# A change to a kernel

A Trainium2 kernel in raw Bass. Each change is traced through the code before it is run; then its result is given, and at the end why.

## The inputs

From the reference program:

~~~python
kernel_name = 'mk_metaformer_d1_conv_nhwc512_r4_15d77f'
_drawn_inputs = setup_inputs
def setup_inputs(seed: int=0):
    np.random.seed(seed)
    _w = jnp.asarray
    def _rec_inputs():
        import jax
        import jax.numpy as jnp
        _gk = jax.random.key(seed)
        x = -0.000125 + 0.9999 * jax.random.normal(jax.random.fold_in(_gk, 1), (16, 16, 16, 128), jnp.float32)
        return x
    x = _rec_inputs()
    def _L0_conv_setup():
        import jax, jax.numpy as jnp
        import numpy as np
        GROUPS = 8
        STRIDES = (1, 1)
        DILATION = (1, 1)
        key = jax.random.key(seed)
        k1, k2, k3 = jax.random.split(key, 3)
        inputs = jax.random.normal(k1, (16, 16, 16, 128), dtype=jnp.float32)
        kernel = jax.random.normal(k2, (3, 3, 128 // GROUPS, 128), dtype=jnp.float32) * 0.05
        bias = jax.random.normal(k3, (128,), dtype=jnp.float32) * 0.05
        return {'inputs': inputs, 'kernel': kernel, 'bias': bias}
    _L0_conv_all = _L0_conv_setup()
    _L0_conv_in = {k: v for k, v in _L0_conv_all.items() if k in ('kernel', 'bias')}
    del _L0_conv_all
    def _L0_ffn_setup():
        import jax, jax.numpy as jnp
        import numpy as np
        B, S, D, H, E, K = (2, 512, 128, 256, 8, 2)
        def _moe(x, router_w, w_gate, w_up, w_down):
            bsz, seq, d = x.shape
            flat = x.reshape(-1, d)
            logits = flat @ router_w.T
            topk_vals, topk_idx = jax.lax.top_k(logits, K)
            topk_w = jax.nn.softmax(topk_vals, axis=-1)
            s = flat.shape[0]
            dense_w = jnp.zeros((s, E), dtype=flat.dtype).at[jnp.arange(s)[:, None], topk_idx].add(topk_w)
            g = jnp.einsum('sd,edh->esh', flat, w_gate)
            u = jnp.einsum('sd,edh->esh', flat, w_up)
            y = jnp.einsum('esh,ehd->esd', jax.nn.silu(g) * u, w_down)
            out = jnp.einsum('esd,se->sd', y, dense_w)
            return out.reshape(bsz, seq, d)
        key = jax.random.key(seed)
        k1, k2, k3, k4, k5 = jax.random.split(key, 5)
        return {'x': jax.random.normal(k1, (B, S, D), dtype=jnp.float32), 'router_w': jax.random.normal(k2, (E, D), dtype=jnp.float32) * D ** (-0.5), 'w_gate': jax.random.normal(k3, (E, D, H), dtype=jnp.float32) * D ** (-0.5), 'w_up': jax.random.normal(k4, (E, D, H), dtype=jnp.float32) * D ** (-0.5), 'w_down': jax.random.normal(k5, (E, H, D), dtype=jnp.float32) * H ** (-0.5)}
    _L0_ffn_all = _L0_ffn_setup()
    _L0_ffn_in = {k: v for k, v in _L0_ffn_all.items() if k in ('router_w', 'w_gate', 'w_up', 'w_down')}
    del _L0_ffn_all
    return {'x': x, 'L0_conv_kernel': _L0_conv_in['kernel'], 'L0_conv_bias': _L0_conv_in['bias'], 'L0_ffn_router_w': _L0_ffn_in['router_w'], 'L0_ffn_w_gate': _L0_ffn_in['w_gate'], 'L0_ffn_w_up': _L0_ffn_in['w_up'], 'L0_ffn_w_down': _L0_ffn_in['w_down']}
def setup_inputs(seed=0):
    import zlib
    import numpy as np
    out = dict(_drawn_inputs(seed))
    spreads = {}
    factors = {}
    for name, (base, spread) in spreads.items():
        noise = np.random.default_rng([zlib.crc32(name.encode()), seed]).standard_normal(out[name].shape)
        drawn = base * np.exp(spread * noise) if base else spread * noise
        out[name] = jnp.asarray(drawn.astype(out[name].dtype))
    for name, factor in factors.items():
        out[name] = (out[name] * factor).astype(out[name].dtype)
    return out
~~~

## The kernel

This version passes the check below. Parts that the changes do not touch are left out, as marked.

~~~python
from contextlib import ExitStack
import numpy as np
import concourse.bass as bass
from concourse import mybir
ALU = mybir.AluOpType
ACT = mybir.ActivationFunctionType
AX = mybir.AxisListType
F32 = mybir.dt.float32
F32R = mybir.dt.float32r
BF16 = mybir.dt.bfloat16
U32 = mybir.dt.uint32
I32 = mybir.dt.int32
P = 128
IMG, HH, WW = 2, 16, 16
PAIRS = HH // 2
N = IMG * HH * WW
TT = N // P
CHUNKS = 8
TOK = CHUNKS * N
E = 8
H = 256
GROUPS = 8
GC = P // GROUPS
CH = 2
HC = P // CH
HG = GROUPS // CH
BANDS = 2 * 3
EPS_CONV, EPS_FFN = 1e-6, 1e-5
BATCHES = [(0, 1), (1, 2), (2, 4), (4, 6), (6, 8)]
SETS = [(0, 3), (3, 5)]
LAST = len(BATCHES) - 1
SET_OF_BATCH = [g for g, (b0, b1) in enumerate(SETS) for _ in range(b0, b1)]
BATCH_OF = [b for b, (c0, c1) in enumerate(BATCHES) for _ in range(c0, c1)]
BATCH_AT = {c1 - 1: b for b, (c0, c1) in enumerate(BATCHES)}
SET_CHUNKS = [(BATCHES[b0][0], BATCHES[b1 - 1][1]) for b0, b1 in SETS]
BT = 2 * TT
NT = [(c1 - c0) * TT for c0, c1 in SET_CHUNKS]
GOFF = [c0 * N for c0, c1 in SET_CHUNKS]
CAP = [nt * P + P for nt in NT]
TILES = [2 * nt + E - 1 for nt in NT]
SLOTS = [(t + 1) // 2 for t in TILES]
FIRST = [sum(SLOTS[:g]) for g in range(len(SETS))]
UNITS = sum(SLOTS)
SET_OF_UNIT = [g for g, s in enumerate(SLOTS) for _ in range(s)]
COUNT = [min(2, TILES[g] - 2 * (u - FIRST[g])) for u, g in enumerate(SET_OF_UNIT)]
X_GROUPS = [(0, 1), (1, 2), (2, 4), (4, 6), (6, 8)]
POOL_GROUPS, POOL_BATCHES = 3, 1
CENTRE_STEP = 3
DVE_PADS = 2
ROW = P + 3
ID, WEIGHT, RSTD = P, P + 1, P + 2
WROW = 2 * 2 * H + 2 * P
RING = 8
YB = 8
NOWHERE = 1 << 20
PIECE = 4
MAGIC = 1597463007.0
NEWTON_STEPS = 10
def metaformer_moe(nc, x_rows, x_cols, conv_k, conv_b, router, gate_up_w, down_w, out):
    zs = [nc.dram_tensor(f"zs{g}", [E * CAP[g] + P, ROW], F32, kind="Internal").ap() for g in range(len(SETS))]
    yb = nc.dram_tensor("yb", [2 * TOK, P], F32, kind="Internal").ap()
    with ExitStack() as ctx:
        def sb(name, shape, dt=F32):
            return ctx.enter_context(nc.sbuf_tensor(name, shape, dt))
        def sem(name):
            return ctx.enter_context(nc.semaphore(name))
        ident = sb("ident", [P, P])
        centre = sb("centre", [P, P])
        ones, upper = sb("ones", [P, P], BF16), sb("upper", [P, P], BF16)
        iod = sb("iod", [P, BT, E])
        ecap = sb("ecap", [P, len(SETS), E])
        tri = sb("tri", [P, E, E])
        tile_id, tile_row = sb("tile_id", [P, 1]), sb("tile_row", [P, 1])
        neghalf = sb("neghalf", [P, BT])
        half = sb("half", [P, 2])
        nulls = sb("nulls", [P, ROW])
        ck = sb("ck", [P, CH * BANDS * 2, GC])
# ... lines 78 to 83 left out
        ew = spare[:, 0:E * 2 * H].rearrange("p (e c) -> p e c", e=E)
        yt = spare[:, 0:2 * max(NT) * P].rearrange("p (k t c) -> p k t c", k=2, c=P)
        wall = sb("wall", [P, E * WROW], F32R)
        wall3 = wall[:].rearrange("p (e c) -> p e c", e=E)
# ... lines 88 to 95 left out
        ve1, ve2 = sb("ve1", [P, CHUNKS * TT]), sb("ve2", [P, CHUNKS * TT])
        rstd1, rstd2 = sb("rstd1", [P, CHUNKS * TT]), sb("rstd2", [P, CHUNKS * TT])
        nmr1 = sb("nmr1", [P, CHUNKS * TT])
        guess = [sb(f"guess{b}", [P, BT]) for b in range(2)]
        square, scaled = sb("square", [P, BT]), sb("scaled", [P, BT])
        mx, mx2 = sb("mx", [P, BT]), sb("mx2", [P, BT])
        is_top, is_top2 = sb("is_top", [P, BT, E]), sb("is_top2", [P, BT, E])
        score, score2 = sb("score", [P, BT, E]), sb("score2", [P, BT, E])
        best, best2 = sb("best", [P, BT]), sb("best2", [P, BT])
        oh = sb("oh", [P, 2, BT, E])
        rest = sb("rest", [P, BT, E])
        mask = sb("mask", [P, BT + 1, E], BF16)
        held_sum = sb("held_sum", [P, E])
        passed = sb("passed", [P, len(BATCHES), E], BF16)
        gap, gap_n, th = sb("gap", [P, BT]), sb("gap_n", [P, BT]), sb("th", [P, BT])
# ... lines 111 to 127 left out
        def bank(name, cols=N):
            return ctx.enter_context(nc.psum_tensor(name, [P, cols], F32))
        ps_z, ps_y0 = bank("ps_z"), bank("ps_y0")
        ps_gu0, ps_gu1 = bank("ps_gu0", 2 * N), bank("ps_gu1", 2 * N)
        ps_h, ps_y1 = bank("ps_h"), bank("ps_y1")
        ps_x = [ps_z[:], ps_y0[:]]
        ps_conv = [ps_gu0[:, 0:N], ps_gu0[:, N:2 * N]]
        ps_t, ps_w = ps_gu1[:, 0:N], ps_gu1[:, N:2 * N]
        ps_gu = [ps_gu0[:], ps_gu1[:]]
        ps_y = [ps_y0[:], ps_y1[:]]
        def ps_route(b):
# ... lines 139 to 156 left out
        pads_zeroed, neghalf_ready, nulls_ready = sem("pads_zeroed"), sem("neghalf_ready"), sem("nulls_ready")
        iod_ready, upper_ready, ids_ready = sem("iod_ready"), sem("upper_ready"), sem("ids_ready")
        own_ready, ckw_ready = sem("own_ready"), sem("ckw_ready")
        rstd1_warm = sem("rstd1_warm")
        rwT_ready, rwc_ready = sem("rwT_ready"), sem("rwc_ready")
        w_ready_ps, w_hi_ready, w_lo_ready = sem("w_ready_ps"), sem("w_hi_ready"), sem("w_lo_ready")
# ... lines 163 to 167 left out
        t_rows_ready, t_copied, logits_ready = sem("t_rows_ready"), sem("t_copied"), sem("logits_ready")
        bn2_ready, mv2_ready, ve2_ready, rstd2_made, newton_step = (
            sem("bn2_ready"), sem("mv2_ready"), sem("ve2_ready"), sem("rstd2_made"), sem("newton_step"))
        top_step, oh2_ready, mask_ready, rank_ready, slot_step, slots_ready = (
            sem("top_step"), sem("oh2_ready"), sem("mask_ready"), sem("rank_ready"),
            sem("slot_step"), sem("slots_ready"))
        held_summed, passed_ready = sem("held_summed"), sem("passed_ready")
        gap_made, gap_ready, th_ready, w_ready = sem("gap_made"), sem("gap_ready"), sem("th_ready"), sem("w_ready")
# ... lines 176 to 197 left out
        def _(sp):
            def load_x(n):
                sp.dma_start(xt[:, n * TT:(n + 1) * TT, :], x_rows[n]).then_inc(x_loaded[n], 16)
            def load_xc(n):
                sp.dma_start(xc[:, n, :], x_cols[n]).then_inc(xc_loaded[n], 16)
            def load_gate_up(e):
                sp.dma_start(ew[:, e], gate_up_w[:, e]).then_inc(ew_loaded[e], 16)
            load_x(0)
            load_x(1)
            load_x(2)
            load_xc(0)
            load_x(3)
            load_xc(1)
            load_x(4)
            load_xc(2)
            load_x(5)
            for e in range(3):
                load_xc(3 + e)
                load_gate_up(e)
            load_x(6)
            load_x(7)
            load_xc(6)
            load_xc(7)
            for e in range(3, E):
                load_gate_up(e)
            sp.dma_start(wall3[:, :, 4 * H:5 * H].bitcast(F32), down_w).then_inc(down_loaded, 16)
            sp.wait_ge(nulls_ready, 2)
            for g in range(len(SETS)):
# ... lines 226 to 284 left out
        def _(pe):
            def keep_warm(times):
                for _ in range(times):
                    nc.tensor.matmul(ps_y1[:, 0:P], ident[:], ident[:], start=True, stop=True)
            def transpose_x(n):
                pe.wait_ge(xn_ready, n + 1)
                if n >= 2:
                    pe.wait_ge(pad_even, n - 1)
                    pe.wait_ge(pad_odd, n - 1)
                for q in range(TT):
                    last = nc.tensor.transpose(ps_x[n % 2][:, q * P:(q + 1) * P], xn[n % 2][:, q, :], ident[:])
                last.then_inc(xnT_ready, 1)
# ... lines 297 to 310 left out
            def transpose_t(n):
                pe.wait_ge(t_ready, n + 1)
                if n >= 1:
                    pe.wait_ge(t_copied, 2 * n)
                for t in range(TT):
                    last = nc.tensor.transpose(ps_t[:, t * P:(t + 1) * P], xc[:, n, t * P:(t + 1) * P], ident[:])
                last.then_inc(t_rows_ready, 1)
            def logits(n):
                b = BATCH_OF[n]
                if n == BATCHES[b][0] and b >= 2:
                    pe.wait_ge(slots_ready, b - 1)
                    if SET_OF_BATCH[b - 2] < SET_OF_BATCH[b - 1]:
                        pe.wait_ge(table_ready, SET_OF_BATCH[b - 1])
# ... lines 324 to 327 left out
                last.then_inc(logits_ready, 1)
            def centre_weights(e):
                pe.wait_ge(ew_loaded[e], 16)
                if e >= 1:
                    pe.wait_ge(w_lo_ready, e)
                nc.tensor.matmul(ps_w, centre[:], ew[:, e], start=True, stop=True).then_inc(w_ready_ps, 1)
            def rank(b):
                held = (BATCHES[b][1] - BATCHES[b][0]) * TT
                pe.wait_ge(mask_ready, b + 1)
                pe.wait_ge(passed_ready, len(SETS) + b - SET_OF_BATCH[b])
                dst = ranks_of(b)
                nc.tensor.matmul(dst, upper[:], mask[:, BT - held:BT + 1, :], start=True, stop=False)
# ... lines 340 to 346 left out
            def table(g):
                pe.wait_ge(entry_ready, g + 1)
                for c in range(2):
                    last = nc.tensor.matmul(table_of(g)[0:1, c * TILES[g]:(c + 1) * TILES[g]],
                                            entry[0:TILES[g], c:c + 1], ident[0:TILES[g], 0:TILES[g]],
                                            start=True, stop=True)
                last.then_inc(table_ps_ready, 1)
# ... lines 354 to 406 left out
            pe.wait_ge(rw_loaded, 16)
            pe.wait_ge(centre_ready, 2)
            nc.tensor.matmul(ps_h[:, 0:E], centre[:], rwT[:], start=True, stop=True).then_inc(rwT_ready, 1)
            keep_warm(8)
            transpose_x(0)
            keep_warm(4)
            pe.wait_ge(ckw_ready, 1)
            for n in range(CHUNKS):
                conv(n, 0)
                if n >= 1:
                    if n == 1:
                        pe.wait_ge(rwc_ready, 1)
                        pe.wait_ge(upper_ready, 4)
                    logits(n - 1)
                    transpose_t(n - 1)
                if n + 1 < CHUNKS:
                    transpose_x(n + 1)
                e = 2 * (n - CENTRE_STEP)
                if 0 <= e < E:
                    centre_weights(e)
                conv(n, 1)
                if n - 1 in BATCH_AT:
                    rank(BATCH_AT[n - 1])
                if 0 <= e < E:
                    centre_weights(e + 1)
                if n == SET_CHUNKS[0][1] + 1:
                    table(0)
            logits(CHUNKS - 1)
# ... lines 435 to 459 left out
        def _(act):
# ... lines 461 to 472 left out
            def pads(n):
                act.wait_ge(xnT_ready, n + 1)
                if n >= 2:
                    act.wait_ge(conv_ready, CH * (n - 1))
                for rows_of, par in parities[:1 if n < DVE_PADS else 2]:
                    nc.scalar.copy(pad[n % 2][rows_of, :, par:par + PAIRS, 1:1 + WW],
                                   ps_x[n % 2][rows_of, :].rearrange(banded, q=CH * IMG, j=PAIRS)
                                   ).then_inc((pad_even, pad_odd)[par], 1)
            def conv_relu(n, h):
                act.wait_ge(conv_ready, CH * n + h + 1)
                if h == 0 and n >= 2:
                    act.wait_ge(t_ready, n - 1)
                for rows_of, par in parities:
                    last = nc.scalar.activation(
                        relu[n % 2][h * HC:(h + 1) * HC, :].rearrange("p (b k m) -> p b k m", b=IMG, k=2)[:, :, par, :],
                        ps_conv[h][rows_of, 0:N // CH].rearrange("p (b m) -> p b m", b=IMG),
                        ACT.Relu, bias=bias[rows_of, h:h + 1])
                last.then_inc(relu_ready, 1)
            def copy_rows(n):
                act.wait_ge(t_rows_ready, n + 1)
                for k in range(2):
                    nc.scalar.copy(rows[:, k, n * TT:(n + 1) * TT, 0:P], ps_t.rearrange("p (t c) -> p t c", t=TT)
                                   ).then_inc(t_copied, 1)
            def row_scalars(b):
# ... lines 497 to 500 left out
                if b >= 1:
                    act.wait_ge(w_ready, b)
                nc.scalar.activation(th[:], gap_n[:], ACT.Tanh, scale=0.5).then_inc(th_ready, 1)
                act.wait_ge(th_ready, b + 1)
                nc.scalar.activation(rows[:, 0, i, WEIGHT], th[:, 0:c], ACT.Identity, bias=half[:, 0:1],
                                     scale=half[:, 0:1])
                nc.scalar.activation(rows[:, 1, i, WEIGHT], th[:, 0:c], ACT.Identity, bias=half[:, 0:1],
                                     scale=half[:, 1:2]).then_inc(w_ready, 1)
            def weight_heads(e):
                act.wait_ge(w_ready_ps, e + 1)
                nc.scalar.copy(wall3[:, e, 0:2 * H], ps_w).then_inc(w_hi_ready, 1)
            def z_heads(u):
                c = COUNT[u] * P
                act.wait_ge(zT_ready, u + 1)
                if u >= 2:
                    act.wait_ge(gu_ready, u - 1)
                nc.scalar.copy(z_hi[u % 2][:].rearrange("p s c -> p (s c)")[:, 0:c], ps_z[:, 0:c]
                               ).then_inc(z_hi_ready, 1)
# ... lines 519 to 535 left out
            act.dma_start(bias[:], conv_b).then_inc(bias_loaded, 16)
            act.dma_start(rwT[:], router).then_inc(rw_loaded, 16)
            act.wait_ge(neghalf_ready, 3)
            nc.scalar.activation(th[:], neghalf[:], ACT.Silu)
            normalise_x(0)
            act.wait_ge(pads_zeroed, 2)
            pads(0)
            normalise_x(1)
            act.wait_ge(bias_loaded, 16)
            for n in range(CHUNKS + 1):
                e = 2 * (n - CENTRE_STEP)
                if n >= 1:
                    conv_relu(n - 1, 1)
                if 0 <= e - 2 < E:
                    weight_heads(e - 1)
                if n - 2 in BATCH_AT:
                    row_scalars(BATCH_AT[n - 2])
                if 1 <= n < CHUNKS - 1:
                    normalise_x(n + 1)
                if n < CHUNKS:
                    conv_relu(n, 0)
                if n >= 1:
                    copy_rows(n - 1)
                if n + 1 < CHUNKS:
                    pads(n + 1)
                if 0 <= e < E:
                    weight_heads(e)
            row_scalars(LAST)
            z_heads(0)
            for u in range(UNITS + 2):
                if u + 1 < UNITS:
# ... lines 567 to 572 left out
        def _(dve):
# ... lines 574 to 583 left out
            def variance_x(group):
                i = tiles_of(X_GROUPS[group])
                dve.wait_ge(mv1_ready, X_GROUPS[group][1])
                nc.vector.tensor_scalar(ve1[:, i], mv1[:, i, 1], 1.0, EPS_CONV, ALU.mult, ALU.add
                                        ).then_inc(ve1_ready, 1)
# ... lines 589 to 608 left out
            def shift_x(group):
                i = tiles_of(X_GROUPS[group])
                if group < POOL_GROUPS:
                    dve.wait_ge(rstd1_made, group + 1)
                else:
                    dve.wait_ge(ve1_ready, group + 1)
                    inverse_root(ve1[:, i], rstd1[:, i])
                nc.vector.scalar_tensor_tensor(nmr1[:, i], mv1[:, i, 0], -1.0, rstd1[:, i], ALU.mult, ALU.mult
                                               ).then_inc(rstd1_ready, 1)
            def pad_odds(n):
                rows_of, par = parities[1]
                dve.wait_ge(xnT_ready, n + 1)
                nc.vector.tensor_copy(pad[n % 2][rows_of, :, par:par + PAIRS, 1:1 + WW],
                                      ps_x[n % 2][rows_of, :].rearrange(banded, q=CH * IMG, j=PAIRS)
                                      ).then_inc(pad_odd, 1)
            def residual(n):
                dve.wait_ge(relu_ready, CH * (n + 1))
                dve.wait_ge(xc_loaded[n], 16)
                nc.vector.tensor_tensor(xc[:, n, :], relu[n % 2][:], xc[:, n, :], ALU.add).then_inc(t_ready, 1)
# ... lines 628 to 637 left out
            def deviation_t(b):
                i = tiles_of(BATCHES[b])
                dve.wait_ge(mv2_ready, BATCHES[b][1])
                nc.vector.tensor_scalar(ve2[:, i], mv2[:, i, 1], 1.0, EPS_FFN, ALU.mult, ALU.add
                                        ).then_inc(ve2_ready, 1)
                if b >= POOL_BATCHES:
                    dve.wait_ge(ve2_ready, b + 1)
                    inverse_root(ve2[:, i], rstd2[:, i])
            def closes(b):
                return b + 1 == SETS[SET_OF_BATCH[b]][1]
            def over_experts(v, held):
                return v[:, 0:held].rearrange("p (t o) -> p t o", o=1).broadcast_to([P, held, E])
            TOP_STEPS = 10
            def top_two(b):
                s, c = b * TOP_STEPS, (BATCHES[b][1] - BATCHES[b][0]) * TT
                logits = logits_of(b)
                dve.wait_ge(logits_ready, BATCHES[b][1])
                nc.vector.tensor_reduce(mx[:, 0:c], logits, AX.X, ALU.max).then_inc(top_step, 1)
                dve.wait_ge(top_step, s + 1)
                nc.vector.tensor_tensor(is_top[:, 0:c], logits, over_experts(mx, c), ALU.is_equal
                                        ).then_inc(top_step, 1)
                dve.wait_ge(top_step, s + 2)
                nc.vector.tensor_tensor(score[:, 0:c], is_top[:, 0:c], iod[:, 0:c], ALU.mult).then_inc(top_step, 1)
                dve.wait_ge(top_step, s + 3)
                nc.vector.tensor_reduce(best[:, 0:c], score[:, 0:c], AX.X, ALU.max).then_inc(top_step, 1)
                dve.wait_ge(top_step, s + 4)
                nc.vector.tensor_tensor(oh[:, 0, 0:c], iod[:, 0:c], over_experts(best, c), ALU.is_equal
                                        ).then_inc(top_step, 1)
                dve.wait_ge(top_step, s + 5)
                nc.vector.scalar_tensor_tensor(rest[:, 0:c], oh[:, 0, 0:c], -1e30, logits, ALU.mult, ALU.add
                                               ).then_inc(top_step, 1)
                dve.wait_ge(top_step, s + 6)
                nc.vector.tensor_reduce(mx2[:, 0:c], rest[:, 0:c], AX.X, ALU.max).then_inc(top_step, 1)
                dve.wait_ge(top_step, s + 7)
                nc.vector.tensor_tensor(is_top2[:, 0:c], rest[:, 0:c], over_experts(mx2, c), ALU.is_equal
                                        ).then_inc(top_step, 1)
                nc.vector.tensor_tensor(gap[:, 0:c], mx[:, 0:c], mx2[:, 0:c], ALU.subtract).then_inc(gap_made, 1)
                dve.wait_ge(top_step, s + 8)
                nc.vector.tensor_tensor(score2[:, 0:c], is_top2[:, 0:c], iod[:, 0:c], ALU.mult).then_inc(top_step, 1)
                dve.wait_ge(top_step, s + 9)
                nc.vector.tensor_reduce(best2[:, 0:c], score2[:, 0:c], AX.X, ALU.max).then_inc(top_step, 1)
                dve.wait_ge(top_step, s + 10)
                nc.vector.tensor_tensor(oh[:, 1, 0:c], iod[:, 0:c], over_experts(best2, c), ALU.is_equal
                                        ).then_inc(oh2_ready, 1)
                dve.wait_ge(oh2_ready, b + 1)
                if b >= 1:
                    dve.wait_ge(rank_ready, b)
                    dve.wait_ge(held_summed, sum(not closes(a) for a in range(b)))
                nc.vector.tensor_tensor(mask[:, BT - c:BT, :], oh[:, 0, 0:c], oh[:, 1, 0:c], ALU.add
                                        ).then_inc(mask_ready, 1)
            def scale_gap(b):
                c = (BATCHES[b][1] - BATCHES[b][0]) * TT
                dve.wait_ge(gap_made, b + 1)
                if b < POOL_BATCHES:
                    dve.wait_ge(rstd2_made, b + 1)
                if b >= 1:
                    dve.wait_ge(th_ready, b)
                nc.vector.tensor_tensor(gap_n[:, 0:c], gap[:, 0:c], rstd2[:, tiles_of(BATCHES[b])], ALU.mult
                                        ).then_inc(gap_ready, 1)
# ... lines 697 to 716 left out
            TABLE_STEPS = 8
            def table(g):
# ... lines 719 to 746 left out
                nc.vector.tensor_scalar(entry[:, 1:2], entry_s[:, 1:2], tile_row[:], float(E * CAP[g]),
                                        ALU.add, ALU.min).then_inc(entry_ready, 1)
            def table_row(g):
                dve.wait_ge(table_ps_ready, g + 1)
                nc.vector.tensor_copy(tab[g][:], table_of(g)[0:1, 0:2 * TILES[g]]).then_inc(table_ready, 1)
            def weight_tails(e):
                dve.wait_ge(w_hi_ready, e + 1)
                nc.vector.tensor_tensor(wall3[:, e, 2 * H:4 * H], ps_w, wall3[:, e, 0:2 * H].bitcast(F32),
                                        ALU.subtract).then_inc(w_lo_ready, 1)
            def z_tails(u):
                c = COUNT[u] * P
                dve.wait_ge(z_hi_ready, u + 1)
                if u >= 2:
                    dve.wait_ge(gu_ready, u - 1)
                nc.vector.tensor_tensor(z_lo[u % 2][:].rearrange("p s c -> p (s c)")[:, 0:c], ps_z[:, 0:c],
                                        z_hi[u % 2][:].rearrange("p s c -> p (s c)")[:, 0:c].bitcast(F32), ALU.subtract
                                        ).then_inc(z_lo_ready, 1)
# ... lines 764 to 787 left out
                                        ).then_inc(rows_ready, 1)
            stats_x(0)
            variance_x(0)
            dve.wait_ge(ck_loaded, 16)
            dve.wait_ge(own_ready, 4)
            nc.vector.tensor_tensor(
                ckw[:].rearrange("p k (a g o) -> p (k a) g o", a=2, g=HG),
                ck[:].rearrange("p k (g o) -> p k g o", g=1).broadcast_to([P, CH * BANDS * 2, HG, GC]),
                own[:].rearrange("p (k g) o -> p k g o", k=1).broadcast_to([P, CH * BANDS * 2, HG, GC]),
                ALU.mult).then_inc(ckw_ready, 1)
            shift_x(0)
            stats_x(1)
            variance_x(1)
            dve.wait_ge(rwT_ready, 1)
            nc.vector.tensor_copy(rwc[:], ps_h[:, 0:E]).then_inc(rwc_ready, 1)
            dve.wait_ge(pads_zeroed, 2)
            pad_odds(0)
            shift_x(1)
            stats_x(2)
            stats_x(3)
            variance_x(2)
            pad_odds(1)
            shift_x(2)
            dve.wait_ge(iod_ready, 6 + len(SETS))
            for n in range(CHUNKS):
                e = 2 * (n - CENTRE_STEP)
                if 0 <= e < E:
                    weight_tails(e)
                residual(n)
                if n - 1 in BATCH_AT:
                    slots(BATCH_AT[n - 1])
                    if not closes(BATCH_AT[n - 1]):
                        pass_on(BATCH_AT[n - 1])
                if n in (2, 4):
                    stats_x(n + 2)
                    stats_x(n + 3)
                    variance_x(n // 2 + 2)
                    shift_x(n // 2 + 2)
                if n == SET_CHUNKS[0][1] + 2:
                    table_row(0)
                stats_t(n)
                if n == SET_CHUNKS[0][1]:
                    table(0)
                if n in BATCH_AT:
                    deviation_t(BATCH_AT[n])
                if 0 <= e < E:
                    weight_tails(e + 1)
                if n in BATCH_AT:
                    top_two(BATCH_AT[n])
                    scale_gap(BATCH_AT[n])
            slots(LAST)
            z_tails(0)
            for u in range(UNITS + 2):
# ... lines 841 to 855 left out
        def _(pool):
            last_row = [nc.gpsimd.to_reg(E * CAP[g] - 1) for g in range(len(SETS))]
            last_token = nc.gpsimd.to_reg(2 * TOK - 1)
            def rstd_x(group):
                i = tiles_of(X_GROUPS[group])
                pool.wait_ge(ve1_ready, group + 1)
                nc.gpsimd.tensor_tensor(rstd1[:, i], ve1[:, i], neghalf[:, 0:i.stop - i.start], ALU.pow
                                        ).then_inc(rstd1_made, 1)
            def rstd_t(b):
                i = tiles_of(BATCHES[b])
                pool.wait_ge(ve2_ready, b + 1)
                nc.gpsimd.tensor_tensor(rstd2[:, i], ve2[:, i], neghalf[:, 0:i.stop - i.start], ALU.pow
                                        ).then_inc(rstd2_made, 1)
            def dispatch(n, first, last):
                b = BATCH_OF[n]
                g = SET_OF_BATCH[b]
                if first == 0:
                    pool.wait_ge(slots_ready, b + 1)
                    pool.wait_ge(w_ready, b + 1)
                    pool.wait_ge(t_copied, 2 * (n + 1))
                for i in range(first, last):
                    t, k = divmod(i, 2)
                    nc.gpsimd.indirect_dma_start(
                        zs[g], bass.IndirectOffsetOnAxis(slot[:, k, n * TT + t:n * TT + t + 1], 0),
                        rows[:, k, n * TT + t, :], None, bounds_check=last_row[g], oob_is_err=False
                    ).then_inc(scattered[n], 16)
            def combine_rows(u):
                pool.wait_ge(y_ready, u + 1)
                for s in range(COUNT[u]):
                    nc.gpsimd.indirect_dma_start(
                        yb, bass.IndirectOffsetOnAxis(zt[:, u % RING, s, ID:ID + 1].bitcast(U32), 0),
                        y[u % YB][:, s, :], None, bounds_check=last_token, oob_is_err=False
                    ).then_inc(y_stored[u % YB], 16)
# ... lines 889 to 915 left out
            nc.gpsimd.memset(upper[:], 1.0).then_inc(upper_ready, 1)
            nc.gpsimd.memset(tri[:], 1.0).then_inc(upper_ready, 1)
            pool.wait_ge(upper_ready, 3)
            nc.gpsimd.affine_select(out=upper[:], in_=upper[:], compare_op=ALU.is_gt, fill=0.0, base=0,
                                    pattern=[[1, P]], channel_multiplier=-1).then_inc(upper_ready, 1)
            rstd_x(1)
            nc.gpsimd.affine_select(out=tri[:], in_=tri[:], compare_op=ALU.is_ge, fill=0.0, base=0,
                                    pattern=[[1, E], [-1, E]], channel_multiplier=0).then_inc(iod_ready, 1)
            nc.gpsimd.iota(iod[:], pattern=[[0, BT], [-1, E]], base=E, channel_multiplier=0,
                           allow_small_or_imprecise_dtypes=True).then_inc(iod_ready, 1)
            for g in range(len(SETS)):
                nc.gpsimd.iota(ecap[:, g, :], pattern=[[CAP[g], E]], base=0, channel_multiplier=0,
                               allow_small_or_imprecise_dtypes=True).then_inc(iod_ready, 1)
                nc.gpsimd.iota(passed[:, SETS[g][0], :], pattern=[[CAP[g] // P, E]], base=0, channel_multiplier=0,
                               allow_small_or_imprecise_dtypes=True).then_inc(passed_ready, 1)
                for k in range(2):
                    nc.gpsimd.iota(rows[:, k, tiles_of(SET_CHUNKS[g]), ID].bitcast(I32), pattern=[[1, NT[g]]],
# ... lines 933 to 937 left out
            nc.gpsimd.memset(mask[:, BT, :], 0.0).then_inc(iod_ready, 1)
            nc.gpsimd.memset(gap_n[:], 0.0).then_inc(iod_ready, 1)
            nc.gpsimd.memset(nulls[:], 0.0).then_inc(nulls_ready, 1)
            pool.wait_ge(nulls_ready, 1)
            nc.gpsimd.memset(nulls[:, ID:ID + 1].bitcast(U32), NOWHERE).then_inc(nulls_ready, 1)
            rstd_x(2)
            rstd_t(0)
            pool.wait_ge(ids_ready, 2 * len(SETS))
            alone = CHUNKS - 2
            for n in range(alone):
                dispatch(n, 0, 2 * TT)
            u = 0
            for n in range(alone, CHUNKS):
                for i in range(0, 2 * TT, 2):
                    dispatch(n, i, i + 2)
                    combine_rows(u)
                    u += 1
            for u in range(u, UNITS):
                combine_rows(u)
def kernel(x, L0_conv_kernel, L0_conv_bias, L0_ffn_router_w, L0_ffn_w_gate, L0_ffn_w_up, L0_ffn_w_down):
    import concourse.bacc as bacc
# ... lines 959 to 965 left out
    arrays = {
# ... lines 967 to 969 left out
        "conv_b": np.tile(np.asarray(L0_conv_bias).reshape(CH, HC).T, (2, 1)),
# ... lines 971 to 976 left out
    args = [nc.dram_tensor(k, a.shape, mybir.dt.from_np(a.dtype), kind="ExternalInput").ap()
            for k, a in arrays.items()]
    out = nc.dram_tensor("out", [TOK, P], F32, kind="ExternalOutput").ap()
# ... lines 980 to 984 left out
~~~

## The check

Each version is built for the chip and then run in the instruction-level simulator with its race detector on. The run must end, and the outputs must be finite and agree with the reference within bounds. A version can fail by a data race, a semaphore race, a deadlock, NaN or inf, wrong values, a read of memory that it has not written, or a refusal by the build. The simulator fills memory that was never written with NaN and refuses most reads of bytes that still belong to an earlier tile.

## Change 1, to the kernel above

~~~diff
--- before.py
+++ after.py
@@ -26,14 +26,13 @@
 HG = GROUPS // CH
 BANDS = 2 * 3
 EPS_CONV, EPS_FFN = 1e-6, 1e-5
-BATCHES = [(0, 1), (1, 2), (2, 4), (4, 6), (6, 8)]
-SETS = [(0, 3), (3, 5)]
+BATCHES = [(n, n + 1) for n in range(CHUNKS)]
+SETS = [(0, 4), (4, 8)]
 LAST = len(BATCHES) - 1
 SET_OF_BATCH = [g for g, (b0, b1) in enumerate(SETS) for _ in range(b0, b1)]
 BATCH_OF = [b for b, (c0, c1) in enumerate(BATCHES) for _ in range(c0, c1)]
-BATCH_AT = {c1 - 1: b for b, (c0, c1) in enumerate(BATCHES)}
 SET_CHUNKS = [(BATCHES[b0][0], BATCHES[b1 - 1][1]) for b0, b1 in SETS]
-BT = 2 * TT
+BT = max(c1 - c0 for c0, c1 in BATCHES) * TT
 NT = [(c1 - c0) * TT for c0, c1 in SET_CHUNKS]
 GOFF = [c0 * N for c0, c1 in SET_CHUNKS]
 CAP = [nt * P + P for nt in NT]
@@ -45,7 +44,7 @@
 COUNT = [min(2, TILES[g] - 2 * (u - FIRST[g])) for u, g in enumerate(SET_OF_UNIT)]
 X_GROUPS = [(0, 1), (1, 2), (2, 4), (4, 6), (6, 8)]
 POOL_GROUPS, POOL_BATCHES = 3, 1
-CENTRE_STEP = 3
+EARLY = 4
 DVE_PADS = 2
 ROW = P + 3
 ID, WEIGHT, RSTD = P, P + 1, P + 2
@@ -67,11 +66,11 @@
         ident = sb("ident", [P, P])
         centre = sb("centre", [P, P])
         ones, upper = sb("ones", [P, P], BF16), sb("upper", [P, P], BF16)
-        iod = sb("iod", [P, BT, E])
+        expert_id = sb("expert_id", [P, E])
         ecap = sb("ecap", [P, len(SETS), E])
         tri = sb("tri", [P, E, E])
         tile_id, tile_row = sb("tile_id", [P, 1]), sb("tile_row", [P, 1])
-        neghalf = sb("neghalf", [P, BT])
+        neghalf = sb("neghalf", [P, 4 * TT])
         half = sb("half", [P, 2])
         nulls = sb("nulls", [P, ROW])
         ck = sb("ck", [P, CH * BANDS * 2, GC])
@@ -96,14 +95,11 @@
         ve1, ve2 = sb("ve1", [P, CHUNKS * TT]), sb("ve2", [P, CHUNKS * TT])
         rstd1, rstd2 = sb("rstd1", [P, CHUNKS * TT]), sb("rstd2", [P, CHUNKS * TT])
         nmr1 = sb("nmr1", [P, CHUNKS * TT])
-        guess = [sb(f"guess{b}", [P, BT]) for b in range(2)]
-        square, scaled = sb("square", [P, BT]), sb("scaled", [P, BT])
-        mx, mx2 = sb("mx", [P, BT]), sb("mx2", [P, BT])
-        is_top, is_top2 = sb("is_top", [P, BT, E]), sb("is_top2", [P, BT, E])
-        score, score2 = sb("score", [P, BT, E]), sb("score2", [P, BT, E])
-        best, best2 = sb("best", [P, BT]), sb("best2", [P, BT])
+        guess = [sb(f"guess{b}", [P, 4 * TT]) for b in range(2)]
+        square, scaled = sb("square", [P, 4 * TT]), sb("scaled", [P, 4 * TT])
+        sorted_l = sb("sorted_l", [P, BT, E])
+        sorted_e = sb("sorted_e", [P, BT, E], U32)
         oh = sb("oh", [P, 2, BT, E])
-        rest = sb("rest", [P, BT, E])
         mask = sb("mask", [P, BT + 1, E], BF16)
         held_sum = sb("held_sum", [P, E])
         passed = sb("passed", [P, len(BATCHES), E], BF16)
@@ -132,7 +128,7 @@
         ps_h, ps_y1 = bank("ps_h"), bank("ps_y1")
         ps_x = [ps_z[:], ps_y0[:]]
         ps_conv = [ps_gu0[:, 0:N], ps_gu0[:, N:2 * N]]
-        ps_t, ps_w = ps_gu1[:, 0:N], ps_gu1[:, N:2 * N]
+        ps_t, ps_w = ps_gu1[:, 0:N], [ps_gu1[:, 0:N]] + [ps_gu1[:, N:2 * N]] * (E - 1)
         ps_gu = [ps_gu0[:], ps_gu1[:]]
         ps_y = [ps_y0[:], ps_y1[:]]
         def ps_route(b):
@@ -168,8 +164,8 @@
         t_rows_ready, t_copied, logits_ready = sem("t_rows_ready"), sem("t_copied"), sem("logits_ready")
         bn2_ready, mv2_ready, ve2_ready, rstd2_made, newton_step = (
             sem("bn2_ready"), sem("mv2_ready"), sem("ve2_ready"), sem("rstd2_made"), sem("newton_step"))
-        top_step, oh2_ready, mask_ready, rank_ready, slot_step, slots_ready = (
-            sem("top_step"), sem("oh2_ready"), sem("mask_ready"), sem("rank_ready"),
+        sorted_ready, chosen_ready, oh_ready, mask_ready, rank_ready, slot_step, slots_ready = (
+            sem("sorted_ready"), sem("chosen_ready"), sem("oh_ready"), sem("mask_ready"), sem("rank_ready"),
             sem("slot_step"), sem("slots_ready"))
         held_summed, passed_ready = sem("held_summed"), sem("passed_ready")
         gap_made, gap_ready, th_ready, w_ready = sem("gap_made"), sem("gap_ready"), sem("th_ready"), sem("w_ready")
@@ -203,23 +199,21 @@
             def load_gate_up(e):
                 sp.dma_start(ew[:, e], gate_up_w[:, e]).then_inc(ew_loaded[e], 16)
             load_x(0)
+            load_gate_up(0)
+            load_gate_up(1)
             load_x(1)
+            load_gate_up(2)
             load_x(2)
             load_xc(0)
+            load_gate_up(3)
             load_x(3)
             load_xc(1)
-            load_x(4)
-            load_xc(2)
-            load_x(5)
-            for e in range(3):
-                load_xc(3 + e)
-                load_gate_up(e)
-            load_x(6)
-            load_x(7)
-            load_xc(6)
-            load_xc(7)
-            for e in range(3, E):
-                load_gate_up(e)
+            for n in range(4, CHUNKS):
+                load_x(n)
+                load_gate_up(n)
+                load_xc(n - 2)
+            load_xc(CHUNKS - 2)
+            load_xc(CHUNKS - 1)
             sp.dma_start(wall3[:, :, 4 * H:5 * H].bitcast(F32), down_w).then_inc(down_loaded, 16)
             sp.wait_ge(nulls_ready, 2)
             for g in range(len(SETS)):
@@ -312,6 +306,8 @@
                 pe.wait_ge(t_ready, n + 1)
                 if n >= 1:
                     pe.wait_ge(t_copied, 2 * n)
+                else:
+                    pe.wait_ge(w_lo_ready, 1)
                 for t in range(TT):
                     last = nc.tensor.transpose(ps_t[:, t * P:(t + 1) * P], xc[:, n, t * P:(t + 1) * P], ident[:])
                 last.then_inc(t_rows_ready, 1)
@@ -328,9 +324,9 @@
                 last.then_inc(logits_ready, 1)
             def centre_weights(e):
                 pe.wait_ge(ew_loaded[e], 16)
-                if e >= 1:
+                if e >= 2:
                     pe.wait_ge(w_lo_ready, e)
-                nc.tensor.matmul(ps_w, centre[:], ew[:, e], start=True, stop=True).then_inc(w_ready_ps, 1)
+                nc.tensor.matmul(ps_w[e], centre[:], ew[:, e], start=True, stop=True).then_inc(w_ready_ps, 1)
             def rank(b):
                 held = (BATCHES[b][1] - BATCHES[b][0]) * TT
                 pe.wait_ge(mask_ready, b + 1)
@@ -407,28 +403,35 @@
             pe.wait_ge(rw_loaded, 16)
             pe.wait_ge(centre_ready, 2)
             nc.tensor.matmul(ps_h[:, 0:E], centre[:], rwT[:], start=True, stop=True).then_inc(rwT_ready, 1)
-            keep_warm(8)
+            centre_weights(0)
+            centre_weights(1)
+            keep_warm(4)
             transpose_x(0)
             keep_warm(4)
             pe.wait_ge(ckw_ready, 1)
-            for n in range(CHUNKS):
+            conv(0, 0)
+            centre_weights(2)
+            conv(0, 1)
+            transpose_x(1)
+            centre_weights(3)
+            pe.wait_ge(rwc_ready, 1)
+            logits(0)
+            transpose_t(0)
+            pe.wait_ge(upper_ready, 4)
+            for n in range(1, CHUNKS):
                 conv(n, 0)
-                if n >= 1:
-                    if n == 1:
-                        pe.wait_ge(rwc_ready, 1)
-                        pe.wait_ge(upper_ready, 4)
+                if n >= 2:
                     logits(n - 1)
                     transpose_t(n - 1)
+                else:
+                    rank(0)
                 if n + 1 < CHUNKS:
                     transpose_x(n + 1)
-                e = 2 * (n - CENTRE_STEP)
-                if 0 <= e < E:
-                    centre_weights(e)
                 conv(n, 1)
-                if n - 1 in BATCH_AT:
-                    rank(BATCH_AT[n - 1])
-                if 0 <= e < E:
-                    centre_weights(e + 1)
+                if n >= 2:
+                    rank(n - 1)
+                if EARLY + n - 1 < E:
+                    centre_weights(EARLY + n - 1)
                 if n == SET_CHUNKS[0][1] + 1:
                     table(0)
             logits(CHUNKS - 1)
@@ -508,7 +511,7 @@
                                      scale=half[:, 1:2]).then_inc(w_ready, 1)
             def weight_heads(e):
                 act.wait_ge(w_ready_ps, e + 1)
-                nc.scalar.copy(wall3[:, e, 0:2 * H], ps_w).then_inc(w_hi_ready, 1)
+                nc.scalar.copy(wall3[:, e, 0:2 * H], ps_w[e]).then_inc(w_hi_ready, 1)
             def z_heads(u):
                 c = COUNT[u] * P
                 act.wait_ge(zT_ready, u + 1)
@@ -536,31 +539,38 @@
             act.dma_start(bias[:], conv_b).then_inc(bias_loaded, 16)
             act.dma_start(rwT[:], router).then_inc(rw_loaded, 16)
             act.wait_ge(neghalf_ready, 3)
-            nc.scalar.activation(th[:], neghalf[:], ACT.Silu)
+            nc.scalar.activation(th[:], neghalf[:, 0:BT], ACT.Silu)
+            weight_heads(0)
             normalise_x(0)
+            weight_heads(1)
             act.wait_ge(pads_zeroed, 2)
             pads(0)
             normalise_x(1)
             act.wait_ge(bias_loaded, 16)
-            for n in range(CHUNKS + 1):
-                e = 2 * (n - CENTRE_STEP)
-                if n >= 1:
-                    conv_relu(n - 1, 1)
-                if 0 <= e - 2 < E:
-                    weight_heads(e - 1)
-                if n - 2 in BATCH_AT:
-                    row_scalars(BATCH_AT[n - 2])
-                if 1 <= n < CHUNKS - 1:
-                    normalise_x(n + 1)
-                if n < CHUNKS:
-                    conv_relu(n, 0)
-                if n >= 1:
+            conv_relu(0, 0)
+            weight_heads(2)
+            conv_relu(0, 1)
+            pads(1)
+            weight_heads(3)
+            copy_rows(0)
+            normalise_x(2)
+            for n in range(1, CHUNKS):
+                conv_relu(n, 0)
+                if n >= 2:
                     copy_rows(n - 1)
                 if n + 1 < CHUNKS:
                     pads(n + 1)
-                if 0 <= e < E:
-                    weight_heads(e)
-            row_scalars(LAST)
+                if n == 1:
+                    row_scalars(0)
+                conv_relu(n, 1)
+                if n + 2 < CHUNKS:
+                    normalise_x(n + 2)
+                if EARLY + n - 1 < E:
+                    weight_heads(EARLY + n - 1)
+                if n >= 2:
+                    row_scalars(n - 1)
+            copy_rows(CHUNKS - 1)
+            row_scalars(CHUNKS - 1)
             z_heads(0)
             for u in range(UNITS + 2):
                 if u + 1 < UNITS:
@@ -645,41 +655,29 @@
                     inverse_root(ve2[:, i], rstd2[:, i])
             def closes(b):
                 return b + 1 == SETS[SET_OF_BATCH[b]][1]
-            def over_experts(v, held):
-                return v[:, 0:held].rearrange("p (t o) -> p t o", o=1).broadcast_to([P, held, E])
-            TOP_STEPS = 10
             def top_two(b):
-                s, c = b * TOP_STEPS, (BATCHES[b][1] - BATCHES[b][0]) * TT
+                c0, c = BATCHES[b][0] * TT, (BATCHES[b][1] - BATCHES[b][0]) * TT
+                done = c0 + c
                 logits = logits_of(b)
                 dve.wait_ge(logits_ready, BATCHES[b][1])
-                nc.vector.tensor_reduce(mx[:, 0:c], logits, AX.X, ALU.max).then_inc(top_step, 1)
-                dve.wait_ge(top_step, s + 1)
-                nc.vector.tensor_tensor(is_top[:, 0:c], logits, over_experts(mx, c), ALU.is_equal
-                                        ).then_inc(top_step, 1)
-                dve.wait_ge(top_step, s + 2)
-                nc.vector.tensor_tensor(score[:, 0:c], is_top[:, 0:c], iod[:, 0:c], ALU.mult).then_inc(top_step, 1)
-                dve.wait_ge(top_step, s + 3)
-                nc.vector.tensor_reduce(best[:, 0:c], score[:, 0:c], AX.X, ALU.max).then_inc(top_step, 1)
-                dve.wait_ge(top_step, s + 4)
-                nc.vector.tensor_tensor(oh[:, 0, 0:c], iod[:, 0:c], over_experts(best, c), ALU.is_equal
-                                        ).then_inc(top_step, 1)
-                dve.wait_ge(top_step, s + 5)
-                nc.vector.scalar_tensor_tensor(rest[:, 0:c], oh[:, 0, 0:c], -1e30, logits, ALU.mult, ALU.add
-                                               ).then_inc(top_step, 1)
-                dve.wait_ge(top_step, s + 6)
-                nc.vector.tensor_reduce(mx2[:, 0:c], rest[:, 0:c], AX.X, ALU.max).then_inc(top_step, 1)
-                dve.wait_ge(top_step, s + 7)
-                nc.vector.tensor_tensor(is_top2[:, 0:c], rest[:, 0:c], over_experts(mx2, c), ALU.is_equal
-                                        ).then_inc(top_step, 1)
-                nc.vector.tensor_tensor(gap[:, 0:c], mx[:, 0:c], mx2[:, 0:c], ALU.subtract).then_inc(gap_made, 1)
-                dve.wait_ge(top_step, s + 8)
-                nc.vector.tensor_tensor(score2[:, 0:c], is_top2[:, 0:c], iod[:, 0:c], ALU.mult).then_inc(top_step, 1)
-                dve.wait_ge(top_step, s + 9)
-                nc.vector.tensor_reduce(best2[:, 0:c], score2[:, 0:c], AX.X, ALU.max).then_inc(top_step, 1)
-                dve.wait_ge(top_step, s + 10)
-                nc.vector.tensor_tensor(oh[:, 1, 0:c], iod[:, 0:c], over_experts(best2, c), ALU.is_equal
-                                        ).then_inc(oh2_ready, 1)
-                dve.wait_ge(oh2_ready, b + 1)
+                if b >= 1:
+                    dve.wait_ge(gap_made, b)
+                    dve.wait_ge(oh_ready, b)
+                for t in range(c):
+                    nc.vector.max(sorted_l[:, t, :], logits[:, t, :]).then_inc(sorted_ready, 1)
+                dve.wait_ge(sorted_ready, done)
+                for t in range(c):
+                    nc.vector.max_index(sorted_e[:, t, :], sorted_l[:, t, :], logits[:, t, :]
+                                        ).then_inc(chosen_ready, 1)
+                nc.vector.tensor_tensor(gap[:, 0:c], sorted_l[:, 0:c, 0], sorted_l[:, 0:c, 1], ALU.subtract
+                                        ).then_inc(gap_made, 1)
+                dve.wait_ge(chosen_ready, done)
+                for k in range(2):
+                    last = nc.vector.tensor_tensor(
+                        oh[:, k, 0:c], expert_id[:].rearrange("p (o e) -> p o e", o=1).broadcast_to([P, c, E]),
+                        sorted_e[:, 0:c, k:k + 1].broadcast_to([P, c, E]), ALU.is_equal)
+                last.then_inc(oh_ready, 1)
+                dve.wait_ge(oh_ready, b + 1)
                 if b >= 1:
                     dve.wait_ge(rank_ready, b)
                     dve.wait_ge(held_summed, sum(not closes(a) for a in range(b)))
@@ -751,7 +749,7 @@
                 nc.vector.tensor_copy(tab[g][:], table_of(g)[0:1, 0:2 * TILES[g]]).then_inc(table_ready, 1)
             def weight_tails(e):
                 dve.wait_ge(w_hi_ready, e + 1)
-                nc.vector.tensor_tensor(wall3[:, e, 2 * H:4 * H], ps_w, wall3[:, e, 0:2 * H].bitcast(F32),
+                nc.vector.tensor_tensor(wall3[:, e, 2 * H:4 * H], ps_w[e], wall3[:, e, 0:2 * H].bitcast(F32),
                                         ALU.subtract).then_inc(w_lo_ready, 1)
             def z_tails(u):
                 c = COUNT[u] * P
@@ -788,6 +786,7 @@
                                         ).then_inc(rows_ready, 1)
             stats_x(0)
             variance_x(0)
+            shift_x(0)
             dve.wait_ge(ck_loaded, 16)
             dve.wait_ge(own_ready, 4)
             nc.vector.tensor_tensor(
@@ -795,46 +794,52 @@
                 ck[:].rearrange("p k (g o) -> p k g o", g=1).broadcast_to([P, CH * BANDS * 2, HG, GC]),
                 own[:].rearrange("p (k g) o -> p k g o", k=1).broadcast_to([P, CH * BANDS * 2, HG, GC]),
                 ALU.mult).then_inc(ckw_ready, 1)
-            shift_x(0)
+            weight_tails(0)
+            dve.wait_ge(pads_zeroed, 2)
+            pad_odds(0)
             stats_x(1)
             variance_x(1)
             dve.wait_ge(rwT_ready, 1)
             nc.vector.tensor_copy(rwc[:], ps_h[:, 0:E]).then_inc(rwc_ready, 1)
-            dve.wait_ge(pads_zeroed, 2)
-            pad_odds(0)
+            weight_tails(1)
             shift_x(1)
             stats_x(2)
+            weight_tails(2)
             stats_x(3)
             variance_x(2)
             pad_odds(1)
+            dve.wait_ge(iod_ready, 6 + len(SETS))
+            residual(0)
             shift_x(2)
-            dve.wait_ge(iod_ready, 6 + len(SETS))
-            for n in range(CHUNKS):
-                e = 2 * (n - CENTRE_STEP)
-                if 0 <= e < E:
-                    weight_tails(e)
+            top_two(0)
+            stats_t(0)
+            deviation_t(0)
+            weight_tails(3)
+            slots(0)
+            scale_gap(0)
+            pass_on(0)
+            stats_x(4)
+            for n in range(1, CHUNKS):
                 residual(n)
-                if n - 1 in BATCH_AT:
-                    slots(BATCH_AT[n - 1])
-                    if not closes(BATCH_AT[n - 1]):
-                        pass_on(BATCH_AT[n - 1])
-                if n in (2, 4):
-                    stats_x(n + 2)
-                    stats_x(n + 3)
-                    variance_x(n // 2 + 2)
-                    shift_x(n // 2 + 2)
-                if n == SET_CHUNKS[0][1] + 2:
-                    table_row(0)
-                stats_t(n)
+                if n >= 2:
+                    slots(n - 1)
+                    if not closes(n - 1):
+                        pass_on(n - 1)
+                if EARLY + n - 1 < E:
+                    weight_tails(EARLY + n - 1)
+                if n <= 3:
+                    stats_x(n + 4)
+                if n in (1, 3):
+                    variance_x(n // 2 + 3)
+                    shift_x(n // 2 + 3)
                 if n == SET_CHUNKS[0][1]:
                     table(0)
-                if n in BATCH_AT:
-                    deviation_t(BATCH_AT[n])
-                if 0 <= e < E:
-                    weight_tails(e + 1)
-                if n in BATCH_AT:
-                    top_two(BATCH_AT[n])
-                    scale_gap(BATCH_AT[n])
+                if n == SET_CHUNKS[0][1] + 1:
+                    table_row(0)
+                top_two(n)
+                stats_t(n)
+                deviation_t(n)
+                scale_gap(n)
             slots(LAST)
             z_tails(0)
             for u in range(UNITS + 2):
@@ -866,14 +871,13 @@
                 pool.wait_ge(ve2_ready, b + 1)
                 nc.gpsimd.tensor_tensor(rstd2[:, i], ve2[:, i], neghalf[:, 0:i.stop - i.start], ALU.pow
                                         ).then_inc(rstd2_made, 1)
-            def dispatch(n, first, last):
+            def dispatch(n):
                 b = BATCH_OF[n]
                 g = SET_OF_BATCH[b]
-                if first == 0:
-                    pool.wait_ge(slots_ready, b + 1)
-                    pool.wait_ge(w_ready, b + 1)
-                    pool.wait_ge(t_copied, 2 * (n + 1))
-                for i in range(first, last):
+                pool.wait_ge(slots_ready, b + 1)
+                pool.wait_ge(w_ready, b + 1)
+                pool.wait_ge(t_copied, 2 * (n + 1))
+                for i in range(2 * TT):
                     t, k = divmod(i, 2)
                     nc.gpsimd.indirect_dma_start(
                         zs[g], bass.IndirectOffsetOnAxis(slot[:, k, n * TT + t:n * TT + t + 1], 0),
@@ -921,7 +925,7 @@
             rstd_x(1)
             nc.gpsimd.affine_select(out=tri[:], in_=tri[:], compare_op=ALU.is_ge, fill=0.0, base=0,
                                     pattern=[[1, E], [-1, E]], channel_multiplier=0).then_inc(iod_ready, 1)
-            nc.gpsimd.iota(iod[:], pattern=[[0, BT], [-1, E]], base=E, channel_multiplier=0,
+            nc.gpsimd.iota(expert_id[:], pattern=[[1, E]], base=0, channel_multiplier=0,
                            allow_small_or_imprecise_dtypes=True).then_inc(iod_ready, 1)
             for g in range(len(SETS)):
                 nc.gpsimd.iota(ecap[:, g, :], pattern=[[CAP[g], E]], base=0, channel_multiplier=0,
@@ -943,16 +947,9 @@
             rstd_x(2)
             rstd_t(0)
             pool.wait_ge(ids_ready, 2 * len(SETS))
-            alone = CHUNKS - 2
-            for n in range(alone):
-                dispatch(n, 0, 2 * TT)
-            u = 0
-            for n in range(alone, CHUNKS):
-                for i in range(0, 2 * TT, 2):
-                    dispatch(n, i, i + 2)
-                    combine_rows(u)
-                    u += 1
-            for u in range(u, UNITS):
+            for n in range(CHUNKS):
+                dispatch(n)
+            for u in range(UNITS):
                 combine_rows(u)
 def kernel(x, L0_conv_kernel, L0_conv_bias, L0_ffn_router_w, L0_ffn_w_gate, L0_ffn_w_up, L0_ffn_w_down):
     import concourse.bacc as bacc
~~~

### Trace

1. Hunks in order.
   - Constants: eight one-chunk batches, SETS (0,4),(4,8), BT from 8 to 4, EARLY=4.
   - SBUF: `iod` becomes `expert_id` [P,8]; `neghalf`, `guess`, `square` and `scaled` become 16 wide; ten top-two scratch tiles go, `sorted_l` and `sorted_e` (U32) come.
   - PSUM: `ps_w` becomes a list, expert 0 in the `ps_t` bank and the rest in the second bank of `ps_gu1`.
   - Semaphores: `top_step` and `oh2_ready` go; `sorted_ready`, `chosen_ready` and `oh_ready` come.
   - SP: gate/up loads move earlier.
   - PE, ACT, DVE: the first chunk is peeled, weights are centred earlier, `top_two` uses max/max_index, and `stats_t`/`deviation_t` follow `top_two`.
   - Pool: `expert_id` iota; all dispatches precede all combines.

2. Derived constants. TT=4. SET_CHUNKS stays (0,4),(4,8), NT 16, TILES 39, SLOTS 20, UNITS 40: unit geometry is unchanged. `mask` is [P,5,8]; a batch writes `mask[:, 0:4]` and Pool zeroes column 4. `passed` has 8 rows, seeded at 0 and 4. SBUF falls: the removed scratch exceeds the two 128-byte sorted tiles and the widened vectors.

3. Is `ps_w[0]` safe beside `ps_t`? Experts 0 and 1 write different 2 KiB banks, so expert 1 needs no wait on expert 0. Expert 2 reuses expert 1's bank after `pe.wait_ge(w_lo_ready, e)` with e=2, hence after DVE read expert 1. ACT reads before DVE through `w_hi_ready`. `transpose_t(0)` overwrites bank 0 after `pe.wait_ge(w_lo_ready, 1)`. Ordered.

4. Could the early loads land on live bytes? `ew` is a view of `spare`. Before the change those DMAs also had no semaphore wait ahead of them on SP, only other loads. Each signals `ew_loaded[e]`, and `centre_weights` waits for 16. The earlier place removes no ordering.

5. Prologue for deadlock. PE: weights 0 and 1, transpose_x(0), conv(0,0), weights 2 (w_lo 2), conv(0,1), transpose_x(1), weights 3 (w_lo 3), logits(0), transpose_t(0). DVE reaches `weight_tails(1)` after pad_odds(0), which of PE's work needs only transpose_x(0). `weight_tails(2)` needs ACT head 2, after normalise_x(1), whose `shift_x(1)` DVE issued earlier. Pool gives rstd_x(1) after variance_x(1), then the constants, then rstd_x(2) after variance_x(2), which precedes the `iod_ready` wait of 8. ACT does conv_relu(0,1), pads(1), head 3, copy_rows(0); DVE's `residual(0)` needs relu_ready 2, already given. No cycle.

6. Is `rank(0)` late for `slots(0)`? PE does conv(1,0) then rank(0); the mask comes from top_two(0), which needs logits(0), already issued. slots(0) and scale_gap(0) follow, then ACT `row_scalars(0)`, which stands before conv_relu(1,1). DVE reaches residual(1) only after scale_gap(0), and ACT's pads(2) needs transpose_x(2) after rank(0). The chain runs forward.

7. Middle trip, n=3. ACT: conv_relu(3,0), copy_rows(2), pads(4), conv_relu(3,1), normalise_x(5), head 6, row_scalars(2). Chunk 5 needs group 3, done by DVE at n=1. DVE: residual(3), slots(2), pass_on(2), tail 6, stats_x(7), group 4, top_two(3), which waits for PE's logits(3) at n=4 after conv(4,0). pads(4) precedes that. ACT at n=4 needs group 4 for normalise_x(6), produced before top_two(3). scale_gap(3) needs `th_ready` 3, row_scalars(2), already issued on ACT. Forward again.

8. Set boundary. rank(4) waits for `passed_ready` 2+4-1=5: two seeds and pass_on of 0, 1, 2; batch 3 closes. logits(5) waits for `table_ready` 1. PE issues table(0) at the end of n=5; DVE makes entries at n=4 and runs `table_row(0)` at n=5 before top_two(5); PE issues logits(5) at n=6. For n=7, logits(6) waits for slots_ready 5, given at DVE n=5.

9. New top-two. Per tile, `nc.vector.max` reads eight logits and writes eight sorted values; batch b ends at 4(b+1), equal to `done`. `max_index` writes U32 after `sorted_ready`. `is_equal` takes F32 ids 0..7 against U32 indices; VectorE converts integers to fp32, exact here. Only one tensor input of each instruction is PSUM. Operands are legal.

10. Hazards in it. `sorted_l` and `sorted_e` are overwritten after `gap_made` b and `oh_ready` b; `chosen_ready` was waited earlier. `oh` was last read by slots(b-1), ahead of top_two(b) and followed by later completion waits. The k=0 one-hot has no increment; the wait on k=1, behind it on the strict FIFO VectorE, covers it. `mask` waits for `rank_ready` b and `held_summed`.

11. Sharper question: `deviation_t(n)` now stands directly before `scale_gap(n)`, which reads `rstd2`; the long top-two chain no longer separates them. The Trainium skill's VectorE page says the drain does not protect a same-engine read after write. For n >= 1 `scale_gap` waits only on `gap_made` and `th_ready`. But `shift_x` calls `inverse_root(ve1[:, i], rstd1[:, i])` and reads `rstd1[:, i]` in the next instruction with no wait of its own, so the unchanged helper must end with its result waited for. Its body is left out; that printed use closes the suspicion.

12. `stats_t(n)` after top_two: PE issues logits(n) then transpose_t(n), and ACT's copy_rows(n) needs neither the deviation nor scale_gap of n. Whatever rows stats_t awaits arrive. Its lines are left out.

13. Pool: `dispatch(7)` waits for slots_ready 8, w_ready 8, t_copied 16. slots(LAST) precedes z_tails(0) on DVE and row_scalars(7) precedes z_heads(0) on ACT, so no dispatch depends on a combine. Stalled y buffers only delay.

14. One unprinted place: set-final batches go from indices 2 and 4 to 3 and 7, so `ps_route` and `table_of` may choose another bank for table 1, beside the units' use of `ps_y1` or `ps_h`. Those lines are left out and support no fault.

15. Weighing: every printed count and order closes. The riskiest new access is the read of `rstd2` right after `inverse_root`, closed by the `nmr1` line in `shift_x`; the tail's bank choice remains a residual risk. The forecast is a pass.

Verdict before the run: it passes the check (chance of passing: 70 in 100).

### Result

The version passed the check. It also gave the right result on a Trainium2 chip.

## Why change 1 passed

A near version deadlocked:

~~~text
DeadlockException: Deadlock detected!
simulate(): machine quiescent with 7 timeline(s) still parked — deadlock:
  Core 0: DVE waits for PE, PE waits for DVE.
  Core 0: DVE is stuck at I-5334 (EventSemaphore, just before kernel.py:667): logits_ready (Sem159) is 5 and must be >= 6. PE I-1152 (Matmult, kernel.py:322) would add 1, but comes 4 instructions after I-1148, where PE is stuck; 2 more instructions would add to it.
  Core 0: PE is stuck at I-1148 (EventSemaphore, just before kernel.py:322): table_ready (Sem189) is 0 and must be >= 1. DVE I-5403 (TensorCopy, kernel.py:749) would add 1, but comes 43 instructions after I-5334, where DVE is stuck; 1 more instruction would add to it.
[cut]
~~~

From that version to this one:

~~~diff
--- before.py
+++ after.py
@@ -835,5 +835,5 @@
                 if n == SET_CHUNKS[0][1]:
                     table(0)
-                if n == SET_CHUNKS[0][1] + 2:
+                if n == SET_CHUNKS[0][1] + 1:
                     table_row(0)
                 top_two(n)
~~~

The rule comes from the code and the message: each engine issues in program order, so a DVE wait must not precede the DVE instruction that the awaited PE work itself needs.

At the set boundary `logits(5)` has b=5, `SET_OF_BATCH[3]`=0 and `SET_OF_BATCH[4]`=1, so PE first runs `pe.wait_ge(table_ready, SET_OF_BATCH[b - 1])`, value 1. On DVE, `top_two(5)` at n=5 waits for `logits_ready` 6. `table_row(0)` must therefore precede `top_two(5)`. The version has `if n == SET_CHUNKS[0][1] + 1:`, which is n=5, printed before `top_two(n)`.

PE can feed it: `table(0)` is issued at the end of PE's n=5, before `logits(5)` at n=6. The printed waits of the `rank(4)` ahead of it are `mask_ready` 5, from `top_two(4)` at DVE's n=4, and `passed_ready` 5, for which `pass_on(2)` stands at DVE's n=3.

The near version kept `+ 2`, n=6. Its message shows DVE parked at `logits_ready` 5 of 6 and PE at `table_ready` 0 of 1. The TensorCopy that would add it, I-5403, comes 43 instructions after DVE's I-5334.

In the kernel before the change `+ 2` was safe: chunk 6 opened batch 4, the first to need `table_ready`, and its `top_two` came at n=7, after `table_row(0)` at n=6.

The trace in hindsight. The forecast was right. Step 8 decided it: it names `table_row(0)` at n=5 before `top_two(5)`, and `logits(5)` at n=6, the order the near version lacked. Step 1 is false in "ten top-two scratch tiles go": nine go (`mx`, `mx2`, `is_top`, `is_top2`, `score`, `score2`, `best`, `best2`, `rest`). Step 11 rested on the left-out `inverse_root`, inferred from `shift_x`; step 12 on left-out `stats_t`; step 10 partly on `slots`. Step 14 left the bank choice of `ps_route` and `table_of` open. The pass, with the right result on the chip, shows no failure from these in the runs made.

To carry over. When batches are split finer or a set boundary moves, recompute the loop trip at which each cross-engine wait first applies. Check that its producer stands on its own engine before any wait on the work that it gates.
